# A change to a kernel

A Trainium2 kernel in raw Bass. Each change is traced through the code before it is run; then its result is given, and at the end why.

## The inputs

From the reference program:

~~~python
kernel_name = 'mk_decoder_preln_d1_seqx_r4_8a57bb'
~~~

The reference program's inputs, by name, type and shape:

~~~text
x: float32 [8, 100, 512]
ctx_2048: float32 [8, 361, 512]
L0_attn_w_qkv: float32 [1536, 512]
L0_attn_b_qkv: float32 [1536]
L0_attn_w_out: float32 [512, 512]
L0_attn_b_out: float32 [512]
L0_xattn_Wq: float32 [512, 512]
L0_xattn_bq: float32 [512]
L0_xattn_Wk: float32 [512, 512]
L0_xattn_bk: float32 [512]
L0_xattn_Wv: float32 [512, 512]
L0_xattn_bv: float32 [512]
L0_xattn_Wo: float32 [512, 512]
L0_xattn_bo: float32 [512]
L0_ffn_gate_w: float32 [8, 512]
L0_ffn_gate_b: float32 [8]
L0_ffn_W1: float32 [8, 256, 512]
L0_ffn_W2: float32 [8, 512, 256]
L0_ffn_W3: float32 [8, 256, 512]
L0_ffn_Ws1: float32 [256, 512]
L0_ffn_Ws2: float32 [512, 256]
L0_ffn_Ws3: float32 [256, 512]
~~~

## The kernel

This version passes the check below. Parts that the changes do not touch are left out, as marked.

~~~python
import concourse.bass as bass
from concourse import mybir
from contextlib import ExitStack
def decoder_layer(nc, x_d, ctx_d, wqk_d, wv_d, wout_d, bqk_d, bv_d, bout_d,
                  xwq_d, xwk_d, xwv_d, xwo_d, xbq_d, xbk_d, xbv_d, xbo_d,
                  gw_d, gb_d, iota_d, tri_d, w13_d, w2_d, out_d):
    F32 = mybir.dt.float32
    F32R = mybir.dt.float32r
    U32 = mybir.dt.uint32
    I32 = mybir.dt.int32
    ALU = mybir.AluOpType
    ACT = mybir.ActivationFunctionType
    AX = mybir.AxisListType
    B, T, D = 8, 100, 512
    S = 361
    SP = S + 1
    KD = D // 128
    NG = 4
    HD = 32
    NE = 8
    FI = 256
    NR = 128
    NT = (2 * B * T - NE) // NR + NE
    SCALE = float(HD) ** -0.5
    MASKED = -1.0e30
    EPS = 1e-5
    KEYS = [128, 128, S - 256]
    NSELF = B * NG
    PASSES = ((0, 0), (1, 0), (0, 1))
    ctx = ExitStack()
    with ctx:
        cursor = [(nc.sbuf_base + 31) // 32 * 32]
        def at(name, shape, dt, offset):
            return nc.alloc_sbuf_tensor_at(name, shape, dt, offset=offset)
# ... lines 35 to 39 left out
        def sb(name, shape, dt=F32):
            t = at(name, shape, dt, cursor[0])
            cursor[0] += size(shape)
            return t
        def sem(name):
            return ctx.enter_context(nc.semaphore(name))
        x = sb("x_res", [T, B, D])
        x_end = cursor[0]
        v = [sb(f"v_{h}", [128, 2, 3, D], F32R) for h in ("hi", "lo")]
        probs_at = cursor[0]
        P = sb("probs", [T, 4, SP])
        pt_at = cursor[0]
# ... lines 52 to 68 stand in the diff
        xbk = sb("xbk", [128, 4])
        xbv = sb("xbv", [128, 4])
        st = sb("bnst", [T, B, 6])
        mv = sb("meanvar", [T, B, 2])
        ve = sb("vareps", [T, B])
        sd = sb("sdev", [T, B])
        r0 = sb("rstd0", [T, B])
        t1 = sb("newt1", [T, B])
        t2 = sb("newt2", [T, B])
        t3 = sb("newt3", [T, B])
        rstd = sb("rstd", [T, B])
# ... lines 80 to 84 left out
        wqk = [sb(f"wqk_{h}", [128, 8, KD, 128], F32R) for h in ("hi", "lo")]
        wv = [sb(f"wv_{h}", [128, KD, D], F32R) for h in ("hi", "lo")]
        wout = [sb(f"wout_{h}", [128, KD, D], F32R) for h in ("hi", "lo")]
# ... lines 88 to 94 left out
        a_wqk = common_end
# ... lines 96 to 106 left out
        def region(start, end):
            where = [start]
            def put(name, shape, dt=F32):
                t = at(name, shape, dt, where[0])
                where[0] += size(shape)
                assert where[0] <= end, (name, where[0], end)
                return t
# ... lines 114 to 153 stand in the diff
        over = tiny("over", [T, NE, NE])
        slot_u = tiny("slot_u", [T, 2, B], U32)
        tmap = tiny("tmap", [1, NT, NE])
        tmapf = tiny("tmapf", [1, NT])
        tmapc = tiny("tmapc", [1, NT])
# ... lines 159 to 161 left out
        scores4 = ctx.enter_context(nc.psum_tensor("scores4", [128, 4, 512], F32))
        more = [ctx.enter_context(nc.psum_tensor(f"bank{i}", [128, 512], F32)) for i in range(4, 8)]
        bank = [scores4[:, i, :] for i in range(4)] + [m[:, :] for m in more]
# ... lines 165 to 170 left out
        gate_in = sem("gate_in")
# ... lines 172 to 178 left out
        var_ok = sem("var_ok")
        ln_ok = sem("ln_ok")
        sdev_ok = sem("sdev_ok")
        xn_ok = sem("xn_ok")
# ... lines 183 to 186 left out
        unit_out = sem("unit_out")
        scores_ok = sem("scores_ok")
        negmax_ok = sem("negmax_ok")
        exp_ok = sem("exp_ok")
# ... lines 191 to 197 left out
        packed = [sem(f"packed{i}") for i in range(2)]
        kpacked = [sem(f"kpacked{i}") for i in range(2)]
        q_stored = [sem(f"q_stored{i}") for i in range(2)]
# ... lines 201 to 209 stand in the diff
        sel_ok = sem("sel_ok")
        cum_mm = sem("cum_mm")
        slots_ok = sem("slots_ok")
        tmap_ok = sem("tmap_ok")
        scattered = sem("scattered")
        sraw_in = sem("sraw_in")
        s_hi = sem("s_hi")
        s_lo = sem("s_lo")
# ... lines 218 to 222 left out
        sdn_mm = sem("sdn_mm")
        sdn_out = sem("sdn_out")
# ... lines 225 to 247 left out
        units, unit_at = [], {}
        def add(*us):
            for u in us:
                unit_at[u] = len(units)
                units.append(u)
            return list(us)
# ... lines 254 to 271 left out
        boundary = add(("O", B - 1, 0))
# ... lines 273 to 276 left out
        for n in range(NSELF + 1):
            b, g = divmod(n, 4)
            a, bb = [], []
            if b + 1 < B:
                a = [("K", b + 1, g)]
                if g < 3:
# ... lines 283 to 295 stand in the diff
            prev_user.append(seen.get(k))
            seen[k] = i
            ubank.append(k)
        hi_units = [u for u in units if u[0] not in ("O", "XO")]
        hi_at = {u: i for i, u in enumerate(hi_units)}
        x_units = [u for u in units if u[0] in ("X", "X2", "X3")]
# ... lines 302 to 305 left out
        def piece(key, src, cols, hi, lo, waits):
            piece_at[key] = len(pieces)
            pieces.append((src, cols, hi, lo, waits))
# ... lines 309 to 341 left out
        def unit_io(u):
            kind, a, b = u
# ... lines 344 to 354 left out
            if kind == "K":
                return bk[:, 0:SP], [y[:, b // 2, b % 2, :] for y in knat], xbk[:, b:b + 1]
            if kind == "V":
                return bk[0:T, :], [y[0:T, a % 2, b, :] for y in v], None
# ... lines 359 to 365 stand in the diff
            return scores4[0:T, :, 0:S]
        def whole(i):
            raw = araw[:, i, :]
# ... lines 369 to 376 left out
        def _(sp):
# ... lines 378 to 388 left out
            for p in range(QP):
                if p >= 2:
                    sp.wait_ge(scores_ok, 8 * (p - 1))
                for dst, half, m0_ in ((pq[p % 2], (0, 1, 0), 0), (pk[p % 2], (0, 0, 1), 4)):
                    sp.wait_ge(unit_out, unit_at[("QK", p, m0_ + 3)] + 1)
# ... lines 394 to 397 left out
            for p in range(QP):
                sp.wait_ge(unit_out, unit_at[("Q", p, 3)] + 1)
# ... lines 400 to 403 left out
            def load_q(b):
                for r, h in enumerate((0, 1, 0)):
                    sp.dma_start(qp[32 * r:32 * r + 32, b % 2, :, :, :].rearrange("p j m t -> p j (m t)").bitcast(F32),
                                 qs_d[h][:, b, :, :].rearrange("(j d) m t -> d j (m t)", d=32)).then_inc(q_loaded[b % 2], 16)
            for par in range(2):
# ... lines 409 to 414 stand in the diff
                    if b > 0:
                        sp.wait_ge(scores_ok, NSELF + 4 * (b - 1) + 2 * h + 2)
                    for r, half in enumerate((0, 0, 1)):
                        for j in range(4):
                            sp.dma_start(kp[32 * r:32 * r + 32, j, 2 * h:2 * h + 2, :].bitcast(F32),
                                         knat[half][32 * j:32 * j + 32, h, :, :].bitcast(F32)).then_inc(kpacked[h], 16)
                if b + 1 < B:
                    load_q(b + 1) if b == 0 else None
                    if b > 0:
# ... lines 424 to 437 stand in the diff
                sp.dma_start(raw13[i][:, :, :, :].rearrange("p k i f -> p (k i f)"), w13_f[bass.ds(e * 128, 128), :]).then_inc(raw13_in[i], 16)
            def load_down(e, i):
                sp.dma_start(raw2[i][:, :, :].rearrange("p k n -> p (k n)"), w2_f[bass.ds(e * 128, 128), :]).then_inc(raw2_in[i], 16)
# ... lines 441 to 447 stand in the diff
                load_down(e, i)
            sp.wait_ge(scattered, 16 * 2 * B)
# ... lines 450 to 466 left out
        def _(pool):
            k = [0]
            def own(ins):
                k[0] += 1
                ins.then_inc(pool_step, 1)
                pool.wait_ge(pool_step, k[0])
            own(nc.gpsimd.memset(ident[:, :], 0.0))
            own(nc.gpsimd.affine_select(out=ident[:, :], in_=ident[:, :], compare_op=ALU.not_equal, fill=1.0,
                                        base=0, pattern=[[-1, 128]], channel_multiplier=1))
            own(nc.gpsimd.memset(maskf[:, :, :], 0.0))
            nc.gpsimd.affine_select(out=maskf[:, :, :], in_=maskf[:, :, :], compare_op=ALU.is_ge, fill=MASKED,
                                    base=0, pattern=[[0, 4], [-1, T]], channel_multiplier=1).then_inc(ident_ok, 1)
# ... lines 479 to 482 left out
            def load(i):
                src, cols, hi, lo, waits = pieces[i]
                pool.dma_start(stage[:, i % 2, 0:cols], src).then_inc(stage_in[i % 2], 16)
            load(0)
            for i, (src, cols, hi, lo, waits) in enumerate(pieces):
# ... lines 488 to 502 left out
                if len(hi.shape) == 4:
                    raw = raw.rearrange("p (a b c) -> p a b c", a=hi.shape[1], b=hi.shape[2])
                else:
                    raw = raw.rearrange("p (a b) -> p a b", a=hi.shape[1])
                own(nc.gpsimd.tensor_copy(hi, raw))
# ... lines 508 to 515 stand in the diff
                for c in range(2):
                    nc.gpsimd.indirect_dma_start(
                        out=xs_d, out_offset=bass.IndirectOffsetOnAxis(ap=slot_u[:, c, b:b + 1], axis=0),
                        in_=xn3[:, b, :], in_offset=None).then_inc(scattered, 16)
            def w2_low(j, i):
                pool.wait_ge(w2_hi, j + 1)
                nc.gpsimd.tensor_tensor(w2[i][1][:, :, :], raw2[i][:, :, :], w2[i][0][:, :, :], ALU.subtract).then_inc(w2_lo, 1)
# ... lines 523 to 530 left out
            for i in range(2):
                pool.wait_ge(y_stored[i], 16 * (NT // 2))
            pool.wait_ge(sdn_mm, B)
            for b in range(B):
                for c in range(2):
# ... lines 536 to 538 left out
                    nc.gpsimd.indirect_dma_start(
                        out=gath[i][:, :], out_offset=None, in_=ys_d,
# ... lines 541 to 546 stand in the diff
            act.dma_start(xbo[:, :], xbo_d.broadcast_to([T, D])).then_inc(const_in, 16)
            def std():
                act.wait_ge(var_ok, std.n + 1)
                std.n += 1
                nc.scalar.activation(sd[:, :], ve[:, :], ACT.Ln).then_inc(ln_ok, 1)
                act.wait_ge(ln_ok, std.n)
                nc.scalar.activation(r0[:, :], sd[:, :], ACT.Exp, scale=-0.5).then_inc(sdev_ok, 1)
            std.n = 0
            def unit_high(u):
                kind, a, b = u
                if kind in ("O", "XO"):
                    return
                i = unit_at[u]
                act.wait_ge(unit_mm, i + 1)
                src, dst, bias = unit_io(u)
                if kind == "QK" and a >= 1:
                    act.wait_ge(packed[(a - 1) % 2], 16 * 24 * ((a - 1) // 2 + 1))
                if kind == "V" and a >= 2:
                    act.wait_ge(pv_ok, 8 * (a - 1))
                if kind == "Q" and a >= 2:
                    act.wait_ge(q_stored[a % 2], 64 * (a // 2))
                if kind == "K" and a >= 1:
                    act.wait_ge(kpacked[b // 2], 16 * 12 * a)
                if kind == "XV":
                    act.wait_ge(pv_ok, NSELF + 4 * (a - 1))
                if bias is None:
                    nc.scalar.activation(dst[0], src, ACT.Copy).then_inc(unit_hi, 1)
                else:
                    nc.scalar.activation(dst[0], src, ACT.Identity, bias=bias).then_inc(unit_hi, 1)
# ... lines 576 to 585 left out
            def exps(n):
# ... lines 587 to 589 left out
                for j in range(4):
                    src = score_ap(n)[:, j, :]
                    last = nc.scalar.activation(P[:, j, 0:src.shape[-1]], src, ACT.Exp, bias=nb[:, j:j + 1],
                                                scale=SCALE, accum_out=rs[:, n % 2, j:j + 1])
                last.then_inc(exp_ok, 1)
            def heads_out(n):
# ... lines 596 to 599 left out
                    act.wait_ge(o_split, n // NG)
                for j in range(4):
# ... lines 602 to 607 stand in the diff
                raw, halves = whole(i)
                nc.scalar.activation(halves[0], raw, ACT.Copy).then_inc(split_hi, 1)
# ... lines 610 to 612 left out
            for first, slots in ((0, self_slots), (NSELF, cross_slots)):
                for s, (ua, ub) in enumerate(slots):
# ... lines 615 to 617 left out
                    for u in ua:
                        unit_high(u)
                    if s > 0 and nchunks(n - 1) > 2:
                        tail_high(n - 1, [2])
                    if s < NSELF:
# ... lines 623 to 640 stand in the diff
                half, it = divmod(c, 2)
                act.wait_ge(sup_mm, c + 1)
                if c >= 2:
                    act.wait_ge(sh_ok, c - 1)
                nc.scalar.activation(sg[:, c % 2, :], bank[2 * (c % 2)][:, 0:4 * T], ACT.Silu).then_inc(ssilu, 1)
                act.wait_ge(sh_ok, c + 1)
                nc.scalar.activation(hS[0][:, it, 4 * T * half:4 * T * (half + 1)], hf[:, c % 2, :], ACT.Copy).then_inc(sh_hi, 1)
            def w13_high(i, turn):
                act.wait_ge(raw13_in[i], 16 * turn)
                nc.scalar.activation(w13[i][0][:, :, :], raw13[i][:, :, :, :].rearrange("p k i f -> p k (i f)"),
                                     ACT.Copy).then_inc(w13_hi, 1)
            def rows_high(j):
                act.wait_ge(xt_mm, j + 1)
                nc.scalar.activation(xgT[0][:, :, :], bank[2][:, :].rearrange("p (k t) -> p k t", k=KD), ACT.Copy).then_inc(xt_hi, 1)
# ... lines 655 to 664 left out
            def step(i, first=False, second=False, last=False):
                for par in range(2):
# ... lines 667 to 678 left out
                    nc.scalar.activation(hTt[0][:, :, :], bank[3][:, 0:FI].rearrange("p (k t) -> p k t", k=2),
                                         ACT.Copy).then_inc(ht_hi, 1)
# ... lines 681 to 689 left out
        def _(dve):
            k = [0]
            def own(ins):
# ... lines 693 to 717 stand in the diff
            def unit_low(u):
                kind, a, b = u
                i = unit_at[u]
                if kind in ("O", "XO"):
                    dve.wait_ge(unit_mm, i + 1)
                    dve.wait_ge(bias_added, a + 1 + (B if kind == "XO" else 0))
                    nc.vector.tensor_tensor(x[:, a, :], bank[ubank[i]][0:T, :], x[:, a, :], ALU.add).then_inc(unit_out, 1)
                    return
                src, dst, bias = unit_io(u)
                dve.wait_ge(unit_hi, hi_at[u] + 1)
                if bias is None:
                    nc.vector.tensor_tensor(dst[1], src, dst[0], ALU.subtract).then_inc(unit_out, 1)
                else:
# ... lines 731 to 737 stand in the diff
                own(nc.vector.tensor_reduce(mx[:, :], score_ap(n), AX.X, ALU.max))
                if n > 0:
                    dve.wait_ge(exp_ok, n)
                nc.vector.tensor_scalar(nb[:, :], mx[:, :], -SCALE, None, ALU.mult).then_inc(negmax_ok, 1)
            def tail_low(n, chunks):
                for c in chunks:
# ... lines 744 to 746 left out
                    nc.vector.tensor_tensor(PT[1][0:kc, c, :], bank[4 + ci % 2][0:kc, 0:4 * T], PT[0][0:kc, c, :],
                                            ALU.subtract).then_inc(pt_lo, 1)
            def norm_probs(n):
                dve.wait_ge(exp_ok, n + 1)
# ... lines 751 to 755 left out
            def heads_split(n):
                b = n // NG
                dve.wait_ge(o_out, n + 1)
                if b > 0:
                    prev = ("O", b - 1, 0) if b <= B else ("XO", b - 1 - B, 0)
# ... lines 761 to 768 stand in the diff
            nc.vector.tensor_copy(identr[:, :], ident[0:T, 0:T])
            nc.vector.tensor_copy(maskr[:, :, :], maskf[:, :, :]).then_inc(consts_ok, 1)
            nc.vector.memset(zeros[:, :], 0.0).then_inc(zero_made, 1)
            for i in range(8):
                dve.wait_ge(split_hi, i + 1)
                raw, halves = whole(i)
                nc.vector.tensor_tensor(halves[1], raw, halves[0], ALU.subtract).then_inc(split_lo, 1)
# ... lines 776 to 778 left out
            for first, slots in ((0, self_slots), (NSELF, cross_slots)):
                for s, (ua, ub) in enumerate(slots):
# ... lines 781 to 785 left out
                    for u in ua:
                        unit_low(u)
                    if s > 0 and nchunks(n - 1) > 2:
                        tail_low(n - 1, [2])
                    if s < NSELF:
# ... lines 791 to 822 stand in the diff
            iob = iota[:, 0:NE].unsqueeze(1).to_broadcast([T, B, NE])
            dve.wait_ge(router_mm, 1)
            lgp = bank[4][0:T, 0:B * NE].rearrange("p (b e) -> p b e", e=NE)
            own(v_.tensor_reduce(sm["gmx"][:, :], lgp, AX.X, ALU.max))
            v_.tensor_tensor(rt["lg"][:, :, :], lgp, wide(sm["gmx"][:, :]), ALU.subtract).then_inc(logits_ok, 1)
# ... lines 828 to 830 left out
            own(v_.tensor_tensor(rt["prob"][:, :, :], rt["sc"][:, :, :], wide(sm["grc"][:, :]), ALU.mult))
            own(v_.tensor_tensor(rt["bi"][:, :, :], rt["prob"][:, :, :],
                                 gbias[:, :].unsqueeze(1).to_broadcast([T, B, NE]), ALU.add))
            for src, top, lt, cand, ix, m in (("bi", "top0", "lt", "cand", "ix0", "m0"),
# ... lines 835 to 838 left out
                own(v_.tensor_reduce(sm[top][:, :], rt[src][:, :, :], AX.X, ALU.max))
                own(v_.tensor_tensor(rt[lt][:, :, :], rt[src][:, :, :], wide(sm[top][:, :]), ALU.is_lt))
                own(v_.scalar_tensor_tensor(rt[cand][:, :, :], rt[lt][:, :, :], float(NE), iob, ALU.mult, ALU.add))
                own(v_.tensor_reduce(sm[ix][:, :], rt[cand][:, :, :], AX.X, ALU.min))
# ... lines 843 to 877 stand in the diff
                dve.wait_ge(ssilu, c + 1)
                if c >= 2:
                    dve.wait_ge(sh_hi, c - 1)
                nc.vector.tensor_tensor(hf[:, c % 2, :], bank[2 * (c % 2) + 1][:, 0:4 * T], sg[:, c % 2, :],
                                        ALU.mult).then_inc(sh_ok, 1)
# ... lines 883 to 888 stand in the diff
            def w13_low(j, i):
                dve.wait_ge(w13_hi, j + 1)
                nc.vector.tensor_tensor(w13[i][1][:, :, :], raw13[i][:, :, :, :].rearrange("p k i f -> p k (i f)"),
                                        w13[i][0][:, :, :], ALU.subtract).then_inc(w13_lo, 1)
            def w2_high(i, turn):
                dve.wait_ge(raw2_in[i], 16 * turn)
                nc.vector.tensor_copy(w2[i][0][:, :, :], raw2[i][:, :, :]).then_inc(w2_hi, 1)
            def rows_low(j):
                dve.wait_ge(xt_hi, j + 1)
                nc.vector.tensor_tensor(xgT[1][:, :, :], bank[2][:, :].rearrange("p (k t) -> p k t", k=KD), xgT[0][:, :, :],
                                        ALU.subtract).then_inc(xt_lo, 1)
# ... lines 900 to 923 left out
            for b in range(B):
                i = (2 * b) % 8
                dve.wait_ge(gathered[i], 16 * (b // 4 + 1))
                own(nc.vector.scalar_tensor_tensor(x[:, b, :], gath[i][:, :], sm["wt0"][:, b:b + 1], x[:, b, :], ALU.mult, ALU.add))
                dve.wait_ge(gathered[i + 1], 16 * (b // 4 + 1))
                nc.vector.scalar_tensor_tensor(x[:, b, :], gath[i + 1][:, :], sm["wt1"][:, b:b + 1], x[:, b, :],
                                               ALU.mult, ALU.add).then_inc(added, 1)
        @block.tensor
        def _(pe):
            def product(out, lhs, rhs, first=True, last=True):
                for t in range(product.tiles):
                    for i, (s, m) in enumerate(PASSES):
                        ins = nc.tensor.matmul(out, lhs(s, t), rhs(m, t), start=first and t == 0 and i == 0,
                                               stop=last and t == product.tiles - 1 and i == 2)
                return ins
            product.tiles = KD
            def unit(u):
                kind, a, b = u
                i = unit_at[u]
                bk = bank[ubank[i]]
                if prev_user[i] is not None:
# ... lines 945 to 952 stand in the diff
                        last = nc.tensor.transpose(bk[:, T * t:T * (t + 1)],
                                                   xn_tile(xn_at[u])[:, 128 * t:128 * (t + 1)],
                                                   ident[0:T, 0:T])
                elif kind == "QK":
                    pe.wait_ge(unit_out, unit_at[("X", a, 1)] + 1)
                    pe.wait_ge(split_lo, b // 2 + 1)
                    last = product(bk[:, 0:2 * T], lambda h, t: wqk[h][:, b, t, :], lambda h, t: xnT[h][:, t, :])
                elif kind == "V":
                    pe.wait_ge(unit_out, unit_at[("X", a, 1)] + 1)
                    pe.wait_ge(split_lo, 6)
                    last = product(bk[0:T, :], lambda h, t: xnT[h][:, t, T * b:T * (b + 1)], lambda h, t: wv[h][:, t, :])
                elif kind in ("O", "XO"):
                    w = wout if kind == "O" else xwo
                    pe.wait_ge(o_split, a + 1 + (B if kind == "XO" else 0))
                    if kind == "O":
                        pe.wait_ge(split_lo, 8)
                    else:
                        pe.wait_ge(late_split, piece_at[("wo", 1)] + 1)
                    last = product(bk[0:T, :], lambda h, t: oTs[h][:, t, :], lambda h, t: w[h][:, t, :])
                elif kind == "Q":
                    pe.wait_ge(unit_out, unit_at[("X2", a, 1)] + 1)
                    pe.wait_ge(late_split, piece_at[("wq", b // 2)] + 1)
                    last = product(bk[:, 0:2 * T], lambda h, t: xwq[h][:, b, t, :], lambda h, t: xnT[h][:, t, :])
                elif kind == "K":
                    pe.wait_ge(late_split, max(piece_at[("cx", a, 1)], piece_at[("wk", 1)]) + 1)
                    last = product(bk[:, 0:SP], lambda h, t: xwk[h][:, b, t, :], lambda h, t: cx[h][:, a % 2, t, :])
                elif kind == "XV":
                    pe.wait_ge(late_split, max(piece_at[("cx", a, 1)], piece_at[("wv", 1)]) + 1)
                    last = product(bk[0:KEYS[b], :], lambda h, t: cx[h][:, a % 2, t, 128 * b:128 * b + KEYS[b]],
                                   lambda h, t: xwv[h][:, t, :])
                last.then_inc(unit_mm, 1)
# ... lines 984 to 1019 left out
            def values(n):
# ... lines 1021 to 1023 left out
                buf, c0 = vslot(n)
# ... lines 1025 to 1040 left out
            for first, slots in ((0, self_slots), (NSELF, cross_slots)):
                for s, (ua, ub) in enumerate(slots):
# ... lines 1043 to 1055 left out
                    for u in ub:
                        unit(u)
                if first == 0:
                    for u in boundary:
# ... lines 1060 to 1091 stand in the diff
            for b in range(B):
                if b >= 3:
                    pe.wait_ge(sdn_out, b - 2)
                product(bank[4 + b % 3][0:T, :], lambda h, t: hS[h][:, t, T * b:T * (b + 1)],
                        lambda h, t: sw2[h][:, t, :]).then_inc(sdn_mm, 1)
# ... lines 1097 to 1178 left out
~~~

## The check

Each version is built for the chip and then run in the instruction-level simulator with its race detector on. The run must end, and the outputs must be finite and agree with the reference within bounds. A version can fail by a data race, a semaphore race, a deadlock, NaN or inf, wrong values, a read of memory that it has not written, or a refusal by the build. The simulator fills memory that was never written with NaN and refuses most reads of bytes that still belong to an earlier tile.

## Change 1, to the kernel above

~~~diff
--- before.py
+++ after.py
@@ -52,17 +52,19 @@
         PT = [sb(f"probsT_{h}", [128, 3, 4 * T], F32R) for h in ("hi", "lo")]
         oT = sb("oT", [128, NG, T])
         oTs = [sb(f"oT_{h}", [128, NG, T], F32R) for h in ("hi", "lo")]
+        stage = sb("stage", [128, 2, 1024])
+        nat_at = cursor[0]
         nat = [sb(f"nat_{h}", [128, 8, 2 * T], F32R) for h in ("hi", "lo")]
         xnT = [sb(f"xnT_{h}", [128, KD, 2 * T], F32R) for h in ("hi", "lo")]
         xn = sb("xn", [T, 2, D])
-        stage = sb("stage", [128, 2, 1024])
-        xn_end = cursor[0]
         bout = sb("bout_bc", [T, D])
+        identr = sb("identr", [T, T], F32R)
+        mask_at = cursor[0]
+        maskr = sb("maskr", [T, 4, T], F32R)
+        mask_end = cursor[0]
         xbo = sb("xbo_bc", [T, D])
         ident = sb("ident", [128, 128])
-        identr = sb("identr", [T, T], F32R)
         maskf = at("maskf", [T, 4, T], F32, probs_at)
-        maskr = sb("maskr", [T, 4, T], F32R)
         bqk = sb("bqk", [128, 8])
         bv = sb("bv", [128, 4])
         xbq = sb("xbq", [128, 4])
@@ -114,40 +116,45 @@
             return put
         early = region(a_wqk, a_wout)
         late = region(a_wout, nc.sbuf_usable_end)
-        low = region(x_end, xn_end)
+        low = region(x_end, nat_at)
+        over_mask = region(mask_at, mask_end)
+        fx_put = region(nat_at, mask_at)
+        fx = [fx_put(f"fx_{h}", [128, KD, B * T], F32R) for h in ("hi", "lo")]
         sw13 = [early(f"sw13_{h}", [128, KD, 2, FI], F32R) for h in ("hi", "lo")]
         sw2 = [early(f"sw2_{h}", [128, 2, D], F32R) for h in ("hi", "lo")]
-        raw13 = [early(f"raw13_{i}", [128, KD, 2, FI]) for i in range(2)]
+        raw13 = [None, early("raw13_1", [128, KD, 2, FI])]
+        raw13[0] = early("raw13_0", [128, KD, 2, FI])
         raw2 = [early(f"raw2_{i}", [128, 2, D]) for i in range(2)]
-        fx = [late(f"fx_{h}", [128, KD, B * T], F32R) for h in ("hi", "lo")]
+        xn_late = at("xn_late", [T, 2, D], F32, a_wqk + 16384 + 2 * 5792)
         hS = [late(f"hS_{h}", [128, 2, B * T], F32R) for h in ("hi", "lo")]
         w13 = [[None, None], [None, None]]
         w2 = [[None, None], [None, None]]
         w13[1] = [late(f"w13_1{h}", [128, KD, 2 * FI], F32R) for h in ("hi", "lo")]
         w2[1] = [late(f"w2_1{h}", [128, 2, D], F32R) for h in ("hi", "lo")]
+        xgT = [late(f"xgT_{h}", [128, KD, 128], F32R) for h in ("hi", "lo")]
+        hTt = [late(f"hTt_{h}", [128, 2, 128], F32R) for h in ("hi", "lo")]
+        sg = late("silu", [128, 2, 4 * T])
+        hf = late("hf", [128, 2, 4 * T])
+        xg = late("xg", [128, 2, D])
+        h_tile = late("h_tile", [128, 2, FI])
+        y_tile = late("y_tile", [128, 2, D])
+        s_tile = late("s_tile", [128, 2, FI])
+        lgT = late("logitsT", [NE, 7 * T])
         xn3 = low("xn3", [T, B, D])
         w13[0] = [low(f"w13_0{h}", [128, KD, 2 * FI], F32R) for h in ("hi", "lo")]
         w2[0] = [low(f"w2_0{h}", [128, 2, D], F32R) for h in ("hi", "lo")]
-        sg = low("silu", [128, 2, 4 * T])
-        hf = low("hf", [128, 2, 4 * T])
-        xg = low("xg", [128, 2, D])
-        h_tile = low("h_tile", [128, 2, FI])
-        y_tile = low("y_tile", [128, 2, D])
-        s_tile = low("s_tile", [128, 2, FI])
-        xgT = [late(f"xgT_{h}", [128, KD, 128], F32R) for h in ("hi", "lo")]
-        hTt = [late(f"hTt_{h}", [128, 2, 128], F32R) for h in ("hi", "lo")]
+        gw = over_mask("gw_raw", [128, KD, NE])
+        gwr = [over_mask(f"gw_{h}", [128, KD, NE], F32R) for h in ("hi", "lo")]
+        gbias = over_mask("gate_bias", [T, NE])
+        iota = over_mask("iota", [T, NT])
+        tri = over_mask("before", [T, NE, NE])
         tiny = low
-        gw = tiny("gw_raw", [128, KD, NE])
-        gwr = [tiny(f"gw_{h}", [128, KD, NE], F32R) for h in ("hi", "lo")]
-        gbias = tiny("gate_bias", [T, NE])
-        iota = tiny("iota", [T, NT])
-        tri = tiny("before", [T, NE, NE])
         rt = {n: tiny(n, [T, B, NE]) for n in ("lg", "sc", "prob", "bi", "lt", "cand", "m0", "bi2", "lt2", "cand2",
-                                               "m1", "pre", "rank", "slots", "ms0", "ms1", "mw0", "mw1", "below")}
+                                               "m1", "slots", "ms0", "ms1", "mw0", "mw1", "below")}
         selr = tiny("selected", [T, B, NE], F32R)
-        beforer = tiny("before_r", [T, T], F32R)
+        beforer = tiny("before_r", [T, 128], F32R)
         onesr = tiny("ones_r", [T, 128], F32R)
-        trif = tiny("before_f", [T, T])
+        trif = tiny("before_f", [T, 128])
         onesf = tiny("ones_f", [T, 128])
         sm = {n: tiny(n, [T, B]) for n in ("gmx", "gsm", "grc", "top0", "ix0", "top1", "ix1", "count", "ntile",
                                            "tstart", "tend", "s0f", "s1f", "wt0", "wt1")}
@@ -201,9 +208,13 @@
         q_loaded = [sem(f"q_loaded{i}") for i in range(2)]
         late_split = sem("late_split")
         zero_made = sem("zero_made")
+        xn3_ok = sem("xn3_ok")
         tri_made = sem("tri_made")
         zero_in = sem("zero_in")
         route_c = sem("route_c")
+        gate_mm = sem("gate_mm")
+        gate_out = sem("gate_out")
+        tri_ok = sem("tri_ok")
         router_mm = sem("router_mm")
         logits_ok = sem("logits_ok")
         gexp = sem("gexp")
@@ -283,13 +294,15 @@
                     bb = [("XV", b + 1, g)]
             if g == 3 and b > 0:
                 bb = bb + [("XO", b - 1, 0)]
+            if g == 0 and b > 1:
+                bb = bb + [("X3", b - 2, 0)]
             cross_slots.append((add(*a), add(*bb)))
         last_o = add(("XO", B - 1, 0))
-        ffn_x = add(*[("X3", b, 0) for b in range(B)])
+        last_x = add(("X3", B - 1, 0))
         first_cross = unit_at[("K", 1, 0)]
         ubank, prev_user, seen = [], [], {}
         for i, u in enumerate(units):
-            if i < first_cross or u[0] == "X3":
+            if i < first_cross:
                 k = J3[i % 3]
             else:
                 k = 7
@@ -359,7 +372,13 @@
             if kind == "XV":
                 return bk[0:KEYS[b], :], [y[0:KEYS[b], a % 2, b, :] for y in v], None
         def xn_tile(i):
-            return xn[:, i % 2, :] if i < 2 * B else xn3[:, i - 2 * B, :]
+            return (xn if i < 2 * B else xn_late)[:, i % 2, :]
+        def x3_row(s):
+            return (s - 8) // 4 if s % 4 == 0 and s >= 8 else None
+        def shared_piece(i, h):
+            if i < KD:
+                return sw13[h][:, i, :, :], raw13[0][:, i, :, :]
+            return sw2[h][:, :, :], raw2[0][:, :, :]
         def score_ap(n):
             if n < NSELF:
                 return bank[n % 2][0:T, 0:4 * T].rearrange("p (j t) -> p j t", j=4)
@@ -409,6 +428,10 @@
                 sp.wait_ge(q_stored[par], 16 * 4 * QP // 2)
             sp.wait_ge(scores_ok, NSELF)
             load_q(0)
+            sp.dma_start(gw[:, :, :], gw_d.rearrange("p (k e) -> p k e", k=KD)).then_inc(gate_in, 16)
+            sp.dma_start(gbias[:, :], gb_d.broadcast_to([T, NE])).then_inc(gate_in, 16)
+            sp.dma_start(iota[:, :], iota_d.broadcast_to([T, NT])).then_inc(gate_in, 16)
+            sp.dma_start(tri[:, :, :].rearrange("p a b -> p (a b)"), tri_d.broadcast_to([T, NE * NE])).then_inc(gate_in, 16)
             for b in range(B):
                 for h in range(2):
                     sp.wait_ge(unit_out, unit_at[("K", b, 2 * h + 1)] + 1)
@@ -424,14 +447,8 @@
                         sp.wait_ge(scores_ok, NSELF + 4 * b)
                         load_q(b + 1)
             sp.wait_ge(unit_mm, max(unit_at[("K", B - 1, 3)], unit_at[("XV", B - 1, 2)]) + 1)
-            sp.wait_ge(kpacked[1], 16 * 12 * B)
             sp.dma_start(raw13[0][:, :, :, :], w13_d[NE].rearrange("p (k i f) -> p k i f", k=KD, i=2)).then_inc(sraw_in, 16)
             sp.dma_start(raw2[0][:, :, :], w2_d[NE].rearrange("p (k n) -> p k n", k=2)).then_inc(sraw_in, 16)
-            sp.wait_ge(unit_out, unit_at[("XO", B - 1, 0)] + 1)
-            sp.dma_start(gw[:, :, :], gw_d.rearrange("p (k e) -> p k e", k=KD)).then_inc(gate_in, 16)
-            sp.dma_start(gbias[:, :], gb_d.broadcast_to([T, NE])).then_inc(gate_in, 16)
-            sp.dma_start(iota[:, :], iota_d.broadcast_to([T, NT])).then_inc(gate_in, 16)
-            sp.dma_start(tri[:, :, :].rearrange("p a b -> p (a b)"), tri_d.broadcast_to([T, NE * NE])).then_inc(gate_in, 16)
             def expert(j):
                 return sp.value_load(tmapi[0:1, bass.ds(j, 1)], min_val=0, max_val=NE - 1)
             def load_up(e, i):
@@ -441,7 +458,7 @@
             def load_x(j, i):
                 sp.dma_start(xg[:, i, :], xs_d[bass.ds(NR * j, NR), :]).then_inc(xg_in[i], 16)
             sp.wait_ge(tmap_ok, 1)
-            sp.wait_ge(s_lo, 2)
+            sp.wait_ge(s_lo, KD + 1)
             for i in range(2):
                 e = expert(i)
                 load_up(e, i)
@@ -508,8 +525,14 @@
                 nc.gpsimd.tensor_tensor(lo, raw, hi, ALU.subtract).then_inc(late_split, 1)
             pool.wait_ge(unit_out, unit_at[("XO", B - 1, 0)] + 1)
             own(nc.gpsimd.memset(onesf[:, :], 1.0))
-            nc.gpsimd.affine_select(out=trif[:, :], in_=onesf[:, 0:T], compare_op=ALU.is_gt, fill=0.0,
-                                    base=0, pattern=[[1, T]], channel_multiplier=-1).then_inc(tri_made, 1)
+            nc.gpsimd.affine_select(out=trif[:, :], in_=onesf[:, :], compare_op=ALU.is_gt, fill=0.0,
+                                    base=0, pattern=[[1, 128]], channel_multiplier=-1).then_inc(tri_made, 1)
+            for b in range(B):
+                pool.wait_ge(xn_ok, 2 * B + b + 1)
+                last = nc.gpsimd.tensor_scalar(xn3[:, b, :], x[:, b, :], mv[:, b, 0:1], rstd[:, b:b + 1],
+                                               ALU.subtract, ALU.mult)
+            last.then_inc(xn3_ok, 1)
+            pool.wait_ge(xn3_ok, 1)
             pool.wait_ge(zero_in, 16)
             pool.wait_ge(slots_ok, 1)
             for b in range(B):
@@ -541,6 +564,7 @@
                         in_offset=bass.IndirectOffsetOnAxis(ap=slot_u[:, c, b:b + 1], axis=0)).then_inc(gathered[i], 16)
         @block.scalar
         def _(act):
+            nc.scalar.preload_act_table_set("natural_log_exp_and_others")
             for dst, src in ((bqk, bqk_d), (bv, bv_d), (xbq, xbq_d), (xbk, xbk_d), (xbv, xbv_d)):
                 act.dma_start(dst[:, :], src).then_inc(const_in, 16)
             act.dma_start(bout[:, :], bout_d.broadcast_to([T, D])).then_inc(const_in, 16)
@@ -602,6 +626,13 @@
                     last = nc.scalar.activation(oT[32 * j:32 * j + 32, g, :], bank[6][32 * j:32 * j + 32, T * j:T * (j + 1)],
                                                 ACT.Identity, bias=bias[32 * j:32 * j + 32, g:g + 1])
                 last.then_inc(o_out, 1)
+            def shared_high(k):
+                act.wait_ge(sraw_in, 32)
+                for i in range(2 * k, min(2 * k + 2, KD + 1)):
+                    dst, src = shared_piece(i, 0)
+                    if i == KD:
+                        act.wait_ge(kpacked[1], 16 * 12 * B)
+                    nc.scalar.activation(dst, src, ACT.Copy).then_inc(s_hi, 1)
             std()
             for i in range(8):
                 act.wait_ge(araw_in[i], 16)
@@ -623,18 +654,21 @@
                         exps(n)
                     if s > 0:
                         heads_out(n - 1)
+                    if first > 0 and x3_row(s) is not None:
+                        std()
+                    if first > 0 and s >= NSELF - 3:
+                        shared_high(s - (NSELF - 3))
                     for u in ub:
                         unit_high(u)
                 if first == 0:
                     std()
                     for u in boundary:
                         unit_high(u)
-            act.wait_ge(sraw_in, 32)
-            nc.scalar.activation(sw13[0][:, :, :, :], raw13[0][:, :, :, :], ACT.Copy).then_inc(s_hi, 1)
-            nc.scalar.activation(sw2[0][:, :, :], raw2[0][:, :, :], ACT.Copy).then_inc(s_hi, 1)
             std()
-            for u in ffn_x:
-                unit_high(u)
+            act.wait_ge(gate_mm, 1)
+            nc.scalar.activation(lgT[:, 0:4 * T], bank[5][0:NE, 0:4 * T], ACT.Copy)
+            nc.scalar.activation(lgT[:, 4 * T:7 * T], bank[3][0:NE, 0:3 * T], ACT.Copy).then_inc(gate_out, 1)
+            unit_high(last_x[0])
             act.wait_ge(logits_ok, 1)
             nc.scalar.activation(rt["sc"][:, :, :], rt["lg"][:, :, :], ACT.Exp).then_inc(gexp, 1)
             for c in range(4):
@@ -693,25 +727,27 @@
                 k[0] += 1
                 ins.then_inc(dve_step, 1)
                 dve.wait_ge(dve_step, k[0])
-            def stats():
-                for b in range(B):
+            def stats(b0, b1):
+                for b in range(b0, b1):
                     last = nc.vector.bn_stats(st[:, b, :], x[:, b, :])
                 own(last)
-                for b in range(B):
+                for b in range(b0, b1):
                     last = nc.vector.bn_aggr(mv[:, b, :], st[:, b, :])
                 own(last)
-                nc.vector.tensor_scalar(ve[:, :], mv[:, :, 1], EPS, None, ALU.add).then_inc(var_ok, 1)
+                nc.vector.tensor_scalar(ve[:, b0:b1], mv[:, b0:b1, 1], EPS, None, ALU.add).then_inc(var_ok, 1)
                 stats.n += 1
+            def newton(b0, b1):
+                c = slice(b0, b1)
                 dve.wait_ge(sdev_ok, stats.n)
-                own(nc.vector.tensor_tensor(t1[:, :], ve[:, :], r0[:, :], ALU.mult))
-                own(nc.vector.tensor_tensor(t2[:, :], t1[:, :], r0[:, :], ALU.mult))
-                own(nc.vector.tensor_scalar(t3[:, :], t2[:, :], -0.5, 1.5, ALU.mult, ALU.add))
-                own(nc.vector.tensor_tensor(rstd[:, :], t3[:, :], r0[:, :], ALU.mult))
+                own(nc.vector.tensor_tensor(t1[:, c], ve[:, c], r0[:, c], ALU.mult))
+                own(nc.vector.tensor_tensor(t2[:, c], t1[:, c], r0[:, c], ALU.mult))
+                own(nc.vector.tensor_scalar(t3[:, c], t2[:, c], -0.5, 1.5, ALU.mult, ALU.add))
+                own(nc.vector.tensor_tensor(rstd[:, c], t3[:, c], r0[:, c], ALU.mult))
             stats.n = 0
             def normalise(i):
                 u = x_units[i]
                 b = unit_row(u)
-                if i >= 2 and u[0] != "X3":
+                if i >= 2:
                     dve.wait_ge(unit_mm, unit_at[x_units[i - 2]] + 1)
                 nc.vector.tensor_scalar(xn_tile(i), x[:, b, :], mv[:, b, 0:1], rstd[:, b:b + 1],
                                         ALU.subtract, ALU.mult).then_inc(xn_ok, 1)
@@ -731,7 +767,7 @@
                     nc.vector.scalar_tensor_tensor(dst[1], src, bias, dst[0], ALU.add, ALU.subtract).then_inc(unit_out, 1)
                 if u in xn_at:
                     nxt = xn_at[u] + 2
-                    if nxt < len(x_units) and x_units[nxt][0] == kind:
+                    if nxt < len(x_units) and x_units[nxt][0] == kind and kind != "X3":
                         normalise(nxt)
             def rowmax(n):
                 dve.wait_ge(scores_ok, n + 1)
@@ -761,8 +797,14 @@
                     dve.wait_ge(unit_mm, unit_at[prev] + 1)
                 own(nc.vector.tensor_copy(oTs[0][:, :, :], oT[:, :, :]))
                 nc.vector.tensor_tensor(oTs[1][:, :, :], oT[:, :, :], oTs[0][:, :, :], ALU.subtract).then_inc(o_split, 1)
+            def shared_low(k):
+                for i in range(2 * k, min(2 * k + 2, KD + 1)):
+                    dve.wait_ge(s_hi, i + 1)
+                    dst, src = shared_piece(i, 1)
+                    nc.vector.tensor_tensor(dst, src, shared_piece(i, 0)[0], ALU.subtract).then_inc(s_lo, 1)
             dve.wait_ge(x_in, 16)
-            stats()
+            stats(0, B)
+            newton(0, B)
             normalise(0)
             normalise(1)
             dve.wait_ge(ident_ok, 1)
@@ -791,32 +833,37 @@
                         norm_probs(n)
                     if s > 0 and (n - 1) % NG == 3:
                         heads_split(n - 1)
+                    if first > 0 and x3_row(s) is not None:
+                        newton(x3_row(s), x3_row(s) + 1)
+                        normalise(2 * B + x3_row(s))
+                    if first > 0 and s >= NSELF - 3:
+                        shared_low(s - (NSELF - 3))
                     for u in ub:
                         unit_low(u)
+                        if u[0] == "XO":
+                            dve.wait_ge(unit_out, unit_at[u] + 1)
+                            stats(u[1], u[1] + 1)
                 if first == 0:
                     unit_low(boundary[0])
-                    own(nc.vector.tensor_copy(t1[:, :], mv[:, :, 0]))
-                    stats()
+                    dve.wait_ge(unit_out, unit_at[boundary[0]] + 1)
+                    stats(0, B)
+                    newton(0, B)
                     normalise(B)
                     normalise(B + 1)
                     for u in boundary[1:]:
                         unit_low(u)
-            dve.wait_ge(s_hi, 2)
-            nc.vector.tensor_tensor(sw13[1][:, :, :, :], raw13[0][:, :, :, :], sw13[0][:, :, :, :], ALU.subtract).then_inc(s_lo, 1)
-            nc.vector.tensor_tensor(sw2[1][:, :, :], raw2[0][:, :, :], sw2[0][:, :, :], ALU.subtract).then_inc(s_lo, 1)
+                    dve.wait_ge(gate_in, 64)
+                    own(nc.vector.tensor_copy(gwr[0][:, :, :], gw[:, :, :]))
+                    nc.vector.tensor_tensor(gwr[1][:, :, :], gw[:, :, :], gwr[0][:, :, :], ALU.subtract).then_inc(route_c, 1)
             unit_low(last_o[0])
-            own(nc.vector.tensor_copy(t1[:, :], mv[:, :, 0]))
-            stats()
-            normalise(2 * B)
-            normalise(2 * B + 1)
-            dve.wait_ge(gate_in, 64)
+            dve.wait_ge(unit_out, unit_at[last_o[0]] + 1)
+            stats(B - 1, B)
             dve.wait_ge(tri_made, 1)
             nc.vector.tensor_copy(beforer[:, :], trif[:, :])
-            nc.vector.tensor_copy(onesr[:, :], onesf[:, :])
-            own(nc.vector.tensor_copy(gwr[0][:, :, :], gw[:, :, :]))
-            nc.vector.tensor_tensor(gwr[1][:, :, :], gw[:, :, :], gwr[0][:, :, :], ALU.subtract).then_inc(route_c, 1)
-            for u in ffn_x:
-                unit_low(u)
+            nc.vector.tensor_copy(onesr[:, :], onesf[:, :]).then_inc(tri_ok, 1)
+            newton(B - 1, B)
+            normalise(3 * B - 1)
+            unit_low(last_x[0])
             def wide(ap):
                 return ap.unsqueeze(2).to_broadcast([T, B, NE])
             v_ = nc.vector
@@ -843,35 +890,30 @@
                 own(v_.tensor_tensor(rt[m][:, :, :], iob, wide(sm[ix][:, :]), ALU.is_equal))
             v_.tensor_tensor(selr[:, :, :], rt["m0"][:, :, :], rt["m1"][:, :, :], ALU.add).then_inc(sel_ok, 1)
             dve.wait_ge(cum_mm, 1)
-            tot = bank[6][0:T, B * NE:2 * B * NE].rearrange("p (b e) -> p b e", e=NE)
-            cum = bank[6][0:T, 0:B * NE].rearrange("p (b e) -> p b e", e=NE)
-            own(v_.memset(rt["pre"][:, 0, :], 0.0))
-            for b in range(1, B):
-                own(v_.tensor_tensor(rt["pre"][:, b, :], tot[:, b - 1, :], rt["pre"][:, b - 1, :], ALU.add))
-            own(v_.tensor_tensor(sm["count"][:, :], tot[:, B - 1, :], rt["pre"][:, B - 1, :], ALU.add))
-            own(v_.scalar_tensor_tensor(over[:, :, :], iob, float(NR), wide(sm["count"][:, :]), ALU.mult, ALU.is_lt))
+            rank = bank[6][0:T, 0:B * NE].rearrange("p (b e) -> p b e", e=NE)
+            count = bank[6][0:T, B * NE:(B + 1) * NE]
+            own(v_.scalar_tensor_tensor(over[:, :, :], iob, float(NR), wide(count), ALU.mult, ALU.is_lt))
             own(v_.tensor_reduce(sm["ntile"][:, :], over[:, :, :], AX.X, ALU.add))
             own(v_.tensor_tensor(rt["below"][:, :, :], tri[:, :, :], sm["ntile"][:, :].unsqueeze(1).to_broadcast([T, NE, NE]),
                                  ALU.mult))
             own(v_.tensor_reduce(sm["tstart"][:, :], rt["below"][:, :, :], AX.X, ALU.add))
+            own(v_.scalar_tensor_tensor(rt["slots"][:, :, :], sm["tstart"][:, :].unsqueeze(1).to_broadcast([T, B, NE]),
+                                        float(NR), rank, ALU.mult, ALU.add))
+            v_.tensor_tensor(rt["ms0"][:, :, :], rt["m0"][:, :, :], rt["slots"][:, :, :], ALU.mult)
+            own(v_.tensor_tensor(rt["ms1"][:, :, :], rt["m1"][:, :, :], rt["slots"][:, :, :], ALU.mult))
+            v_.tensor_reduce(sm["s0f"][:, :], rt["ms0"][:, :, :], AX.X, ALU.add)
+            own(v_.tensor_reduce(sm["s1f"][:, :], rt["ms1"][:, :, :], AX.X, ALU.add))
+            v_.tensor_copy(slot_u[:, 0, :], sm["s0f"][:, :])
+            v_.tensor_copy(slot_u[:, 1, :], sm["s1f"][:, :]).then_inc(slots_ok, 1)
             own(v_.tensor_tensor(sm["tend"][:, :], sm["tstart"][:, :], sm["ntile"][:, :], ALU.add))
             own(v_.tensor_tensor(tmap[:, :, :], sm["tend"][0:1, :].unsqueeze(1).to_broadcast([1, NT, NE]),
                                  iota[0:1, :].unsqueeze(2).to_broadcast([1, NT, NE]), ALU.is_le))
             own(v_.tensor_reduce(tmapf[:, :], tmap[:, :, :], AX.X, ALU.add))
             own(v_.tensor_scalar(tmapc[:, :], tmapf[:, :], float(NE - 1), None, ALU.min))
             v_.tensor_copy(tmapi[:, :], tmapc[:, :]).then_inc(tmap_ok, 1)
-            own(v_.tensor_tensor(rt["rank"][:, :, :], cum, rt["pre"][:, :, :], ALU.add))
-            own(v_.scalar_tensor_tensor(rt["slots"][:, :, :], sm["tstart"][:, :].unsqueeze(1).to_broadcast([T, B, NE]),
-                                        float(NR), rt["rank"][:, :, :], ALU.mult, ALU.add))
-            own(v_.tensor_tensor(rt["ms0"][:, :, :], rt["m0"][:, :, :], rt["slots"][:, :, :], ALU.mult))
-            own(v_.tensor_tensor(rt["ms1"][:, :, :], rt["m1"][:, :, :], rt["slots"][:, :, :], ALU.mult))
-            own(v_.tensor_reduce(sm["s0f"][:, :], rt["ms0"][:, :, :], AX.X, ALU.add))
-            own(v_.tensor_reduce(sm["s1f"][:, :], rt["ms1"][:, :, :], AX.X, ALU.add))
-            v_.tensor_copy(slot_u[:, 0, :], sm["s0f"][:, :])
-            v_.tensor_copy(slot_u[:, 1, :], sm["s1f"][:, :]).then_inc(slots_ok, 1)
-            own(v_.tensor_tensor(rt["mw0"][:, :, :], rt["m0"][:, :, :], rt["prob"][:, :, :], ALU.mult))
+            v_.tensor_tensor(rt["mw0"][:, :, :], rt["m0"][:, :, :], rt["prob"][:, :, :], ALU.mult)
             own(v_.tensor_tensor(rt["mw1"][:, :, :], rt["m1"][:, :, :], rt["prob"][:, :, :], ALU.mult))
-            own(v_.tensor_reduce(sm["wt0"][:, :], rt["mw0"][:, :, :], AX.X, ALU.add))
+            v_.tensor_reduce(sm["wt0"][:, :], rt["mw0"][:, :, :], AX.X, ALU.add)
             own(v_.tensor_reduce(sm["wt1"][:, :], rt["mw1"][:, :, :], AX.X, ALU.add))
             for c in range(4):
                 half, it = divmod(c, 2)
@@ -883,6 +925,7 @@
                 dve.wait_ge(sh_hi, c + 1)
                 span = slice(4 * T * half, 4 * T * (half + 1))
                 nc.vector.tensor_tensor(hS[1][:, it, span], hf[:, c % 2, :], hS[0][:, it, span], ALU.subtract).then_inc(sh_lo, 1)
+            dve.wait_ge(xn3_ok, 1)
             for b in range(B):
                 dve.wait_ge(sdn_mm, b + 1)
                 nc.vector.tensor_tensor(x[:, b, :], bank[4 + b % 3][0:T, :], x[:, b, :], ALU.add).then_inc(sdn_out, 1)
@@ -945,8 +988,6 @@
                     pe.wait_ge(unit_out, prev_user[i] + 1)
                 if kind in ("X", "X2", "X3"):
                     pe.wait_ge(xn_ok, xn_at[u] + 1)
-                    if kind == "X3" and a == 0:
-                        pe.wait_ge(exp_ok, 2 * NSELF)
                     if xn_at[u] == 0:
                         pe.wait_ge(ident_ok, 1)
                     for t in range(KD):
@@ -1060,32 +1101,43 @@
                         unit(u)
             for u in last_o:
                 unit(u)
-            def logits(b):
-                if b == 0:
-                    pe.wait_ge(route_c, 1)
-                pe.wait_ge(unit_out, unit_at[("X3", b, 0)] + 1)
-                return product(bank[4][0:T, NE * b:NE * (b + 1)], lambda h, t: fx[h][:, t, T * b:T * (b + 1)],
-                               lambda h, t: gwr[h][:, t, :])
-            for i, u in enumerate(ffn_x):
-                unit(u)
-                if i > 0:
-                    logits(i - 1)
-            logits(B - 1).then_inc(router_mm, 1)
-            for c in range(4):
+            pe.wait_ge(route_c, 1)
+            pe.wait_ge(unit_out, unit_at[("X3", B - 2, 0)] + 1)
+            pe.wait_ge(exp_ok, 2 * NSELF)
+            for out, c0, c1 in ((bank[5], 0, 4), (bank[3], 4, 7)):
+                last = product(out[0:NE, 0:T * (c1 - c0)], lambda h, t: gwr[h][:, t, :],
+                               lambda h, t: fx[h][:, t, T * c0:T * c1])
+            last.then_inc(gate_mm, 1)
+            def shared_up(c):
                 half, it = divmod(c, 2)
-                if c == 0:
-                    pe.wait_ge(s_lo, 2)
                 if c >= 2:
                     pe.wait_ge(sh_ok, c - 1)
                 for w in range(2):
                     last = product(bank[2 * (c % 2) + w][:, 0:4 * T], lambda h, t: sw13[h][:, t, w, 128 * it:128 * (it + 1)],
                                    lambda h, t: fx[h][:, t, 4 * T * half:4 * T * (half + 1)])
                 last.then_inc(sup_mm, 1)
-                if c == 1:
-                    pe.wait_ge(sel_ok, 1)
-                    sel = selr[:, :, :].rearrange("p b e -> p (b e)")
-                    nc.tensor.matmul(bank[6][0:T, 0:B * NE], beforer[:, :], sel, start=True, stop=True)
-                    nc.tensor.matmul(bank[6][:, B * NE:2 * B * NE], onesr[:, :], sel, start=True, stop=True).then_inc(cum_mm, 1)
+            unit(last_x[0])
+            pe.wait_ge(gate_out, 1)
+            for b in range(B - 1):
+                nc.tensor.transpose(bank[4][0:T, NE * b:NE * (b + 1)], lgT[:, T * b:T * (b + 1)], ident[0:NE, 0:NE])
+            pe.wait_ge(unit_out, unit_at[last_x[0]] + 1)
+            product(bank[4][0:T, NE * (B - 1):NE * B], lambda h, t: fx[h][:, t, T * (B - 1):T * B],
+                    lambda h, t: gwr[h][:, t, :]).then_inc(router_mm, 1)
+            pe.wait_ge(s_lo, KD + 1)
+            shared_up(0)
+            pe.wait_ge(sel_ok, 1)
+            pe.wait_ge(tri_ok, 1)
+            nc.tensor.matmul(bank[6][:, 0:B * NE], beforer[:, :], selr[:, :, :].rearrange("p b e -> p (b e)"),
+                             start=True, stop=False)
+            for d in range(1, B):
+                nc.tensor.matmul(bank[6][:, NE * d:NE * B], onesr[:, :], selr[:, 0:B - d, :].rearrange("p b e -> p (b e)"),
+                                 start=False, stop=d == B - 1)
+            for b in range(B):
+                last = nc.tensor.matmul(bank[6][:, NE * B:NE * (B + 1)], onesr[:, :], selr[:, b, :],
+                                        start=b == 0, stop=b == B - 1)
+            last.then_inc(cum_mm, 1)
+            for c in range(1, 4):
+                shared_up(c)
             pe.wait_ge(sh_lo, 4)
             pe.wait_ge(slots_ok, 1)
             product.tiles = 2
~~~

### Trace

**Step 1. The hunks in order.**
- Layout: `stage` moves before `nat_at`; `identr` and `maskr` move behind `bout`.
- Regions: `low` ends at `nat_at`. `fx` goes over nat/xnT/xn/bout/identr. The gate constants go over maskr. `raw13[0]` and `raw13[1]` swap places, `xn_late` and lgT are new, and sg/hf/xg/tiles move to `late`. `pre` and `rank` go; `beforer` and `trif` widen to 128.
- Semaphores `xn3_ok`, `gate_mm`, `gate_out`, `tri_ok`.
- Units: X3 rows 0..6 enter the cross slots, row 7 is `last_x`; all use bank 7.
- Helpers `x3_row`, `shared_piece`.
- SP: gate loads earlier, one `kpacked` wait removed, `s_lo` target KD+1.
- Pool: computes `xn3`.
- ACT: table preload, `shared_high`, more `std()`, gate copies.
- DVE: split `stats`/`newton`, `shared_low`, rank read from PSUM, fewer `own`.
- PE: gate product, transposes, prefix sums by matmul.

**Step 2. Do the regions fit?**
`low` spans v 24576 + P 5792 + PT 9600 + oT 1600 + oTs 3200 + stage 8192 = 52960. It holds xn3 16384 + w13[0] 16384 + w2[0] 8192 = 40960, leaving 12000. The small ones: 17 rt tiles 4352, selr 256, four 512 tiles 2048, sm 480, over 256, slot_u 64, tmap 640, tmapf and tmapc 192; about 8300. Lines 159 to 161 are left out, with about 3.7 KB spare.
`fx_put`: 12800 + 6400 + 4096 + 2048 + 416 = 25760 against 25600; it fits.
`over_mask`: 128 + 256 + 32 + about 96 + 256 = 768 against 1600.
`early`: 16384 + 8192 + 16384 + 8192 = 49152, exactly wqk plus wv, unchanged. `late` trades 25600 for about 21.5 KB.

**Step 3. Is fx written over something live?**
The first fx write is X3 row 0 at cross slot 8. nat is read by the QK and Q store DMAs; SP waits for all `q_stored` before `load_q(0)`, which feeds cross scores. xnT was read by Q units, xn by X2, all before `first_cross`. bout belongs to self O, finished at the boundary. fx_lo covers the first 256 bytes of identr. Its readers are in left-out PE lines; it is F32R beside the causal mask, while P is F32, whose transposes would take `ident`. Nothing printed reads it in the cross phase.

**Step 4. Gate constants over maskr.**
SP issues the four loads after `sp.wait_ge(scores_ok, NSELF)`, so every masked score is complete. They add 4 × 16 = 64, and DVE waits `gate_in, 64` after the boundary units. SP needs only Q outputs and self scores by then, all produced earlier. No cycle.

**Step 5. xn_late and the shared expert's bytes.**
From a_wqk, xn_late is 27968..32064. 5792 is 2·2·362·4, one knat half, so the offset is a 16384-byte pair plus both knat halves. The table at lines 96 to 106 is left out, but the place is the gap below 32768. `raw13_1` covers it (24576..32768) and is loaded only after `tmap_ok`, later than every X3.
raw13_0 is now 32768..40960. Could xwo live there? raw2_0 at 40960 was already loaded after only K/XV waits, before XO row 7, so a 16384-byte xwo pair is not there. The `unit_mm` wait for K and XV remains. sw2 at 16384..24576 covers knat: `if i == KD: act.wait_ge(kpacked[1], 16 * 12 * B)` precedes it, and exps(63) before it implies all last-row packed keys that scores consumed. sw13 at 0..16384 now gets written at slot 29, behind `sraw_in`.

**Step 6. Counts of std, stats and newton.**
Stats: initial, boundary, XO rows 0..6 at slots 7, 11, ..., 31, last: 10. ACT `std()`: 1 + 1 + 7 (slots 8..32) + 1 = 10. Slot 7: stats(0,1), var_ok 3. Slot 8: ACT raises sdev_ok to 3, newton waits 3. Stats at slot 11 rewrites ve only after that wait, so ACT's whole-tile read of ve is ordered. Slot 32: row 6. After the loop: row 7.

**Step 7. X3 ordering and a possible cycle.**
At slot 8 PE's X3(0) waits xn_ok 17; DVE gives it after newton, ACT's std comes before its ub units. Nothing before newton waits on X3. normalise(18) waits X3(0)'s `unit_mm`, protecting the two xn_late halves. Unit order matches on all three engines, since X3 is in `bb`. The last X3 waits XO row 7 through `prev_user`.

**Step 8. shared_high and shared_low.**
Slots 29, 30, 31, 32 give i = 0,1 | 2,3 | 4 | none: five increments, matching KD+1 = 5. At slot 29 ACT waits `sraw_in, 32`. SP needs K(7,3), XV(7,2) and scores_ok 32 + 24 + 4 = 60, all from slots up to 27. No lock.

**Step 9. Gate product.**
bank[5] and bank[3] get [8,400] and [8,300], within one bank each. `exp_ok 2*NSELF` frees bank 3; bank 5 was read by the probability splits that values consumed, lines left out. ACT copies into lgT, `gate_out` precedes the seven transposes into bank 4, [8,100] to [100,8] with `ident[0:8,0:8]`, all F32. Row 7 is a direct product at columns 56..64; its `start` clears bits, not data, as the Trainium skill states in PSUM. DVE waits `router_mm`. PE's unit(last_x) needs std, which ACT does before its gate_mm wait.

**Step 10. Prefix sums in bank 6.**
First matmul starts over 64 columns. For d=1 it adds sel rows 0..6 into columns 8..64; d=7 adds row 0 into 56..64. Block b receives before·sel_b plus every earlier sel: the old rank. The bits of all those columns are set, so each adds. Counts in 64..72 start after those groups and accumulate eight times; clearing the earlier bits leaves finished data. `stop` is set only on the last d, but by the same page `last_mm` has no observable effect on hardware. `tri_ok` and `sel_ok` are waited. Each DVE instruction reads one PSUM input.

**Step 11. Dropped `own` calls.**
ms0 is followed by own(ms1) before the s0f reduction; s0f by own(s1f) before the copies; mw0 and wt0 likewise. ACT and DVE are strict FIFO queues in the Trainium skill's TensorE page, and the own wait on the later instruction stands between each pair.

**Step 12. Pool's xn3.**
Pool starts after XO row 7, so v is dead. It waits 2B+b+1, 17..24, and reads x, mv, rstd, final per row. `xn3_ok` precedes the scatter, and `dve.wait_ge(xn3_ok, 1)` precedes DVE's next writes to x. onesf and trif lie over oT/oTs/stage, dead by then. tri_made does not depend on the last normalise, so DVE's wait closes.

**Step 13. Weighing.**
No printed line gives a fault. The riskiest new access is fx over nat through identr, closed by the unit order with its first write at slot 8; then xn_late, resting on the unseen table, and the unstopped column groups of bank 6. The forecast is a pass.

Verdict before the run: it passes the check (chance of passing: 77 in 100).

### Result

The version passed the check.

## Why change 1 passed

A near version failed with a data race:

~~~text
RaceCondition: Single-core race (core 0)
WRITE(x_res_49) without proper synchronization with prior op READ(x_res_49) which is Pool instruction #100, but this WRITE is only synchronized with Pool instructions through #99.
Prior Instruction I-973 :  PL TensorScalarPtr wait:S[xn_ok]>=17 out=[dt.float32@xn3_141_set:[[4096, 100], [1, 512]]] in=[dt.float32@x_res_49_set:[[4096, 100], [1, 512]], dt.float32@meanvar_76_set:[[16, 100], [1, 1]], dt.float32@rstd_83_set:[[8, 100], [1, 1]]] op0=AluOpType.subtract reverse0=False op1=AluOpType.mult reverse1=False apply_transpose=False is_tensor_scalar_addr=False is_scalar_tensor_tensor=False is_tensor_tensor_scan=False negate_second_output=False 
[cut]
~~~

From that version to this one:

~~~diff
--- before.py
+++ after.py
@@ -926,4 +926,5 @@
                 span = slice(4 * T * half, 4 * T * (half + 1))
                 nc.vector.tensor_tensor(hS[1][:, it, span], hf[:, c % 2, :], hS[0][:, it, span], ALU.subtract).then_inc(sh_lo, 1)
+            dve.wait_ge(xn3_ok, 1)
             for b in range(B):
                 dve.wait_ge(sdn_mm, b + 1)
~~~

In this change Pool builds `xn3`: `nc.gpsimd.tensor_scalar(xn3[:, b, :], x[:, b, :], ...)` reads every row of `x`. DVE later overwrites those rows in place with `nc.vector.tensor_tensor(x[:, b, :], bank[4 + b % 3][0:T, :], x[:, b, :], ALU.add)`.

Before each of those writes DVE waits on `sdn_mm`, a PE semaphore. The printed chain behind it (`sh_lo`, `sh_hi`, `ssilu`, `sup_mm`) contains no wait for Pool's eight reads. DVE's `tri_made` wait covers only Pool work placed before them. Pool's own `pool.wait_ge(xn3_ok, 1)` holds back Pool alone.

The line that closes it is `dve.wait_ge(xn3_ok, 1)`. The increment sits on the last of Pool's eight reads, and all eight cover the same T partitions.

The near version lacks only this line. Its message names a WRITE of `x_res_49` against Pool instruction #100, I-973, a TensorScalarPtr that waits `S[xn_ok]>=17` and is therefore row b = 0. The write is ordered with Pool only through #99, likely the `affine_select` that raises `tri_made`. The writing instruction is cut from the message; likely it is the first `sdn_out` addition.

The deciding rule comes from the message and from the skill's architecture page: engines run in parallel and are ordered only through semaphores.

On a chip. No chip run of this version is shown, and a pass in the simulator leaves that open.

The trace in hindsight. The forecast was right. Step 12 decided it: it names the Pool reads of `x` and `xn3_ok` before "DVE's next writes to x", the hazard the near run shows. Step 13 ranked `fx` as riskiest instead.

Step 12 is false in "onesf and trif lie over oT/oTs/stage". `low` places `trif` at 46592 and `onesf` at 47104 to 47616, while `stage` spans 44768 to 52960. Both lie over `stage` only.

Step 5 rested on the left-out offset table; its claim that the `xwo` pair is absent from 32768 was inferred from the earlier load of `raw2_0` at 40960, and holds only if the two halves are adjacent, which is not printed. Steps 3 and 9 rested on left-out lines for readers of `nat` and `identr` and for banks 4 and 5. The pass settles these doubts for the checker only.

To carry over. When a change makes another engine read a buffer that a later instruction updates in place, check that the updating engine waits for the last of those reads; a wait on the reader's own queue, or on an earlier semaphore from that engine, does not order the write.
